# A change to a kernel

A Trainium2 kernel in Tile for eight cores. Each change is traced through the code before it is run; then its result is given, and at the end why.

## The inputs

From the reference program:

~~~python
kernel_name = 'mk_early_fusion_d1_tok_img512_r4_9b5503'
~~~

The reference program's inputs, by name, type and shape, before any split over the cores:

~~~text
x: bfloat16 [16, 3, 224, 224]
txt: bfloat16 [16, 128, 128]
L0_tok_W_main: bfloat16 [64, 768]
L0_tok_b_main: bfloat16 [64]
L0_tok_W_sx: bfloat16 [16, 768]
L0_tok_b_sx: bfloat16 [16]
L0_tok_W_sy: bfloat16 [16, 768]
L0_tok_b_sy: bfloat16 [16]
L0_tok_ln_g: bfloat16 [128]
L0_tok_ln_b: bfloat16 [128]
L0_attn_Wq: bfloat16 [128, 128]
L0_attn_Wk: bfloat16 [128, 128]
L0_attn_Wv: bfloat16 [128, 128]
L0_attn_gn_weight: bfloat16 [128]
L0_attn_gn_bias: bfloat16 [128]
L0_ffn_gate_w: bfloat16 [8, 128]
L0_ffn_w1: bfloat16 [8, 512, 128]
L0_ffn_w2: bfloat16 [8, 128, 512]
L0_ffn_w3: bfloat16 [8, 512, 128]
L0_ffn_sw1: bfloat16 [512, 128]
L0_ffn_sw2: bfloat16 [128, 512]
~~~

## The kernel

This version passes the check below.

~~~python
import numpy as np
import concourse.bass as bass
import concourse.tile as tile
from concourse import mybir
from concourse.libnrt import (
    PhysicalAddress,
    get_dma_mask_from_physical,
    logical_to_physical_core_id,
)
DT = mybir.dt
F32, F32R, BF16, FP16 = DT.float32, DT.float32r, DT.bfloat16, DT.float16
ACTF = mybir.ActivationFunctionType
ALU = mybir.AluOpType
AX = mybir.AxisListType
EPS = 1e-5
S = 324
NI = 196
CK = [(0, 98), (98, 98), (196, 128)]
CAP = 192
HC = 96
NSLOT = 8 * CAP
GROUP = [list(range(8))]
_ALL8 = ("core_a", "core_b", "hbm")
def input_shard_spec():
    return {
        "x": (_ALL8, None, None, None),
        "txt": (_ALL8, None, None),
        "L0_ffn_w1": (_ALL8, None, None),
        "L0_ffn_w2": (_ALL8, None, None),
        "L0_ffn_w3": (_ALL8, None, None),
    }
def _tables():
    D = 128
    sv = (np.arange(0, D, 2, dtype=np.float64) + 0.4 * D) / (1.4 * D)
    sc = sv[None] ** (np.arange(S)[:, None] / 512.0)
    fr = 1.0 / 10000.0 ** (np.arange(64) / 64.0)
    ang = np.arange(S)[:, None] * fr[None]
    sin = np.repeat(np.sin(ang) * sc, 2, -1)
    cos = np.repeat(np.cos(ang) * sc, 2, -1)
    sin[:, 0::2] *= -1.0
    dec = np.broadcast_to(0.9 ** np.arange(S)[None, :], (128, S))
    p = np.arange(128)
    gavg = (p[:, None] // 16 == p[None, :] // 16) / 16.0
    ident = np.eye(128)
    vdec = np.stack([0.9 ** -(float(s0) + p) for s0, _ in CK], 1)
    phi = ((p % 64 < 48) & (p % 16 >= 8)).astype(float)[:, None]
    plo = ((p % 64 < 48) & (p % 16 < 8)).astype(float)[:, None]
    even = ((p // 16) % 2 == 0).astype(float)[:, None]
    prow = np.stack([p + float(HC) * k for k in range(16)], 1)
    valid = np.stack([(p < CK[j % 3][1]).astype(float) for j in range(6)], 1)
    a1 = np.concatenate([phi, plo, even, 1 - even, prow, valid, vdec, ident - 1.0 / 128, ident - gavg, gavg, ident], 1).astype(np.float32)
    a2 = np.concatenate([cos.T, sin.T, dec], 1).astype(np.float32)
    cmask = (p[:, None] <= p[None, :]).astype(float)
    bdiag = (p[:, None] // 16 == p[None, :] // 16).astype(float)
    lstrict = (p[:, None] < p[None, :]).astype(float)
    b = np.concatenate([cmask, bdiag, lstrict], 1).astype(np.float32)
    iota = np.broadcast_to(np.arange(NSLOT)[None, :], (128, NSLOT)).astype(np.float16)
    return a1, a2, b, iota, np.eye(128).astype(np.float16)
def kernel(tc, ins, outs):
    import ml_dtypes
    nc = tc.nc
    out = outs[0]
    ta1, ta2, tb, tiota, tid16 = _tables()
    d_a1 = nc.inline_tensor(ta1, name="tab_a1")
    d_a2 = nc.inline_tensor(ta2, name="tab_a2")
    d_b = nc.inline_tensor(tb.astype(ml_dtypes.bfloat16), name="tab_b")
    d_idb = nc.inline_tensor(np.eye(128).astype(ml_dtypes.bfloat16), name="tab_idb")
    d_iota = nc.inline_tensor(tiota, name="tab_iota")
    d_id16 = nc.inline_tensor(tid16, name="tab_id16")
    from contextlib import ExitStack
    with ExitStack() as st:
        P = st.enter_context(tc.tile_pool(name="p", bufs=1))
        W2 = st.enter_context(tc.tile_pool(name="w2", bufs=2))
        R = st.enter_context(tc.tile_pool(name="r", bufs=6, space=bass.MemoryType.PSUM))
        FP = st.enter_context(tc.tile_pool(name="fp", bufs=1, space=bass.MemoryType.PSUM))
        est = ExitStack()
        E = est.enter_context(tc.tile_pool(name="e", bufs=1))
        def bank(dtype=F32, n=512):
            return R.tile([128, n], dtype, name="bk", tag="bk")
        nc.scalar.preload_act_table_set("natural_log_exp_and_others")
        X = E.tile([128, 14, 224], BF16, name="X")
        WN = E.tile([96, 4, 16, 16], BF16, name="WN")
        IDB_ = P.tile([128, 128], BF16, name="IDB")
        IDB = IDB_[:]
        A1 = P.tile([128, ta1.shape[1]], F32, name="A1")
        A2 = P.tile([128, 3, S], F32, name="A2")
        B_ = P.tile([128, 384], BF16, name="B_")
        txt = P.tile([128, 2, 128], BF16, name="txt")
        nc.vector.memset(WN[:, 3, :, :], 0.0)
        def loadx(eng, b, c):
            eng.dma_start(X[64 * b + 16 * c : 64 * b + 16 * c + 16, :, :], ins["x"][b, c].rearrange("(n p) w -> p n w", p=16))
        nc.sync.dma_start(IDB_[:], d_idb[:, :])
        nc.scalar.dma_start(WN[0:64, 0:3], ins["L0_tok_W_main"][:, :].rearrange("o (c p q) -> o c p q", c=3, p=16))
        nc.scalar.dma_start(WN[64:80, 0:3], ins["L0_tok_W_sx"][:, :].rearrange("o (c p q) -> o c p q", c=3, p=16))
        wsy = ins["L0_tok_W_sy"][:, :].rearrange("o (c p q) -> o c p q", c=3, p=16)
        for k in range(2):
            nc.scalar.dma_start(WN[80:96, 0:3, 8 * k : 8 * k + 8], wsy[:, :, 8 - 8 * k : 16 - 8 * k])
        nc.sync.dma_start(A1[:], d_a1[:, :])
        for c in range(3):
            loadx(nc.sync, 0, c)
        nc.gpsimd.dma_start(txt[:], ins["txt"][:, :, :].rearrange("b t d -> t b d"))
        for c in range(3):
            loadx(nc.gpsimd if c else nc.scalar, 1, c)
        nc.sync.dma_start(A2[:], d_a2[:, :].rearrange("p (a s) -> p a s", a=3))
        rows5 = E.tile([5, 128], BF16, name="rows5")
        for name, row, lo, hi in [
            ("L0_tok_b_main", 0, 0, 64),
            ("L0_tok_b_sx", 0, 64, 80),
            ("L0_tok_b_sx", 0, 80, 96),
            ("L0_tok_b_sy", 0, 96, 112),
            ("L0_tok_b_sy", 0, 112, 128),
            ("L0_tok_ln_g", 1, 0, 128),
            ("L0_tok_ln_b", 2, 0, 128),
            ("L0_attn_gn_weight", 3, 0, 128),
            ("L0_attn_gn_bias", 4, 0, 128),
        ]:
            nc.sync.dma_start(rows5[row : row + 1, lo:hi], ins[name][:].rearrange("(o p) -> o p", o=1))
        qkv = P.tile([128, 3, 128], BF16, name="qkv")
        for i, nm in ((1, "L0_attn_Wk"), (0, "L0_attn_Wq"), (2, "L0_attn_Wv")):
            nc.gpsimd.dma_start(qkv[:, i, :], ins[nm][:, :])
        nc.sync.dma_start(B_[:], d_b[:, :])
        w1n = E.tile([128, 4, 128], BF16, name="w1n")
        w3n = E.tile([128, 4, 128], BF16, name="w3n")
        w2n = E.tile([128, 512], BF16, name="w2n")
        nc.gpsimd.dma_start(w1n[:], ins["L0_ffn_w1"][0].rearrange("(c p) d -> p c d", p=128))
        nc.gpsimd.dma_start(w3n[:], ins["L0_ffn_w3"][0].rearrange("(c p) d -> p c d", p=128))
        nc.gpsimd.dma_start(w2n[:], ins["L0_ffn_w2"][0])
        gw = P.tile([8, 128], BF16, name="gw")
        nc.sync.dma_start(gw[:], ins["L0_ffn_gate_w"][:, :])
        s1n = E.tile([128, 4, 128], BF16, name="s1n")
        s2n = E.tile([128, 512], BF16, name="s2n")
        nc.sync.dma_start(s1n[:], ins["L0_ffn_sw1"][:, :].rearrange("(c p) d -> p c d", p=128))
        nc.sync.dma_start(s2n[:], ins["L0_ffn_sw2"][:, :])
        iota = P.tile([128, NSLOT], FP16, name="iota")
        nc.sync.dma_start(iota[:], d_iota[:, :])
        id16 = P.tile([128, 128], FP16, name="id16")
        nc.sync.dma_start(id16[:], d_id16[:, :])
        PHI, PLO, EVEN, ODD = (A1[:, i : i + 1] for i in range(4))
        PROW = A1[:, 4:20]
        VALID = A1[:, 20:26]
        VDEC = A1[:, 26:29]
        CEN, CGR, GAVG, ID32 = (A1[:, 29 + 128 * i : 29 + 128 * i + 128] for i in range(4))
        CMASK, BDIAG, LSTR = (B_[:, 128 * i : 128 * i + 128] for i in range(3))
        onesr = P.tile([128, 128], F32R, name="onesr")
        ones32 = P.tile([128, 128], F32, name="ones32")
        nc.vector.memset(ones32[:], 1.0 / 128.0)
        nc.vector.tensor_copy(onesr[:], ones32[:])
        onesb = P.tile([128, 128], BF16, name="onesb")
        nc.vector.memset(onesb[:], 1.0)
        epsc = P.tile([128, 1], F32, name="epsc")
        nc.vector.memset(epsc[:], EPS)
        U = E.tile([128, 16, 128], BF16, name="U")
        XS = E.tile([128, 16, 32], BF16, name="XS")
        YS = E.tile([128, 32, 32], BF16, name="YS")
        nc.vector.memset(U[:, :, 64:96], 0.0)
        nc.vector.memset(XS[:], 0.0)
        nc.vector.memset(YS[:], 0.0)
        VX = P.tile([128, 6, 288], F32, name="VX")
        nc.gpsimd.memset(VX[:].rearrange("p a b -> p (a b)"), 0.0)
        class Stream:
            pass
        def mkstream(name, n, nb, b0, s0, chunks):
            s = Stream()
            s.name, s.n, s.nb, s.b0, s.s0, s.chunks = name, n, nb, b0, s0, chunks
            for t, dt in (("HT", F32), ("XH", BF16), ("XL", BF16), ("KN", F32), ("Q", F32), ("QE", F32), ("QO", F32)):
                setattr(s, t, P.tile([128, n], dt, name=f"{t}_{name}"))
            return s
        ST = mkstream("t", 256, 2, 0, NI, [(0, 128, 0, 2), (128, 128, 1, 2)])
        SI = [mkstream(f"i{b}", NI, 1, b, 0, [(0, 98, b, 0), (98, 98, b, 1)]) for b in range(2)]
        def rows(s, name, dtype=F32, k=1):
            nm = f"{name}_{'t' if s is ST else 'i'}"
            return W2.tile([128, k * s.n], dtype, name=nm, tag=nm, bufs=1 if s is ST else 2)
        def rstd(dst, var):
            nc.scalar.activation(dst, var, ACTF.Ln, bias=epsc[:])
            nc.scalar.activation(dst, dst, ACTF.Exp, scale=-0.5)
        def var_rstd(s, sq, avg):
            vp = bank()
            nc.tensor.matmul(vp[:, 0 : s.n], avg, sq[:], start=True, stop=True)
            rs = rows(s, "rs")
            rstd(rs[:], vp[:, 0 : s.n])
            return rs
        def front(s, src, bc):
            n = s.n
            cp = bank()
            nc.tensor.matmul(cp[:, 0:n], CEN, src, start=True, stop=True)
            sq = rows(s, "sq", F32R)
            if bc is None:
                nc.scalar.activation(sq[:], cp[:, 0:n], ACTF.Square)
            else:
                nc.scalar.activation(sq[:], cp[:, 0:n], ACTF.Square, bias=bc)
            yield
            rs = var_rstd(s, sq, onesr[:])
            x = rows(s, "x")
            if bc is None:
                nc.vector.tensor_tensor(x[:], cp[:, 0:n], rs[:], ALU.mult)
            else:
                nc.vector.scalar_tensor_tensor(x[:], cp[:, 0:n], bc, rs[:], ALU.add, ALU.mult)
            nc.vector.tensor_copy(s.XH[:], x[:])
            nc.gpsimd.tensor_tensor(s.XL[:], x[:], s.XH[:], ALU.subtract)
            yield
            pk, pq, pv = bank(), bank(), bank()
            for pp, i in ((pk, 1), (pq, 0)):
                for a, w in enumerate((qkv[:, i, :], qkvs[:, i, :])):
                    for xx in (s.XH, s.XL):
                        nc.tensor.matmul(pp[:, a * n : a * n + n], w, xx[:], start=(xx is s.XH), stop=(xx is s.XL), skip_group_check=True)
            for k, (c0, m, b, ci) in enumerate(s.chunks):
                for xx in (s.XH, s.XL):
                    nc.tensor.matmul(pv[0:m, 128 * k : 128 * k + 128], xx[:, c0 : c0 + m], qkv[:, 2, :], start=(xx is s.XH), stop=(xx is s.XL), skip_group_check=True)
            cs = A2[:, 0:2, s.s0 : s.s0 + n // s.nb]
            if s.nb == 2:
                cs = cs.unsqueeze(2).to_broadcast([128, 2, 2, 128])
            def split(ap):
                if s.nb == 2:
                    return ap.rearrange("p (a b t) -> p a b t", a=2, b=2)
                return ap.rearrange("p (a t) -> p a t", a=2)
            abk = rows(s, "abk", k=2)
            nc.vector.tensor_tensor(split(abk[:]), split(pk[:, 0 : 2 * n]), cs, ALU.mult)
            abq = rows(s, "abq", k=2)
            nc.vector.tensor_tensor(split(abq[:]), split(pq[:, 0 : 2 * n]), cs, ALU.mult)
            s.R = rows(s, "r")
            nc.gpsimd.tensor_tensor(s.R[:], abq[:, 0:n], abq[:, n : 2 * n], ALU.add)
            yield
            kc = bank()
            nc.tensor.matmul(kc[:, 0:n], CGR, abk[:, 0:n], start=True, stop=False)
            nc.tensor.matmul(kc[:, 0:n], CGR, abk[:, n : 2 * n], start=False, stop=True)
            ksq = rows(s, "sq", F32R)
            nc.scalar.activation(ksq[:], kc[:, 0:n], ACTF.Square)
            yield
            krs = var_rstd(s, ksq, gavr[:])
            nc.vector.scalar_tensor_tensor(s.KN[:], kc[:, 0:n], bias32[:, 3:4], krs[:], ALU.mult, ALU.mult)
            nc.gpsimd.tensor_scalar(s.KN[:], s.KN[:], 1.0, bias32[:, 4:5], ALU.mult, ALU.add)
            for k, (c0, m, b, ci) in enumerate(s.chunks):
                vt = VX[0:m, 3 * b + ci, :].rearrange("p (r x) -> p r x", r=2)[:, :, 0:128].rearrange("p r (g h) -> p r g h", g=4)[:, :, :, 0:16]
                nc.scalar.activation(vt, pv[0:m, 128 * k : 128 * k + 128].rearrange("p (g r h) -> p r g h", g=4, r=2), ACTF.Copy, scale=VDEC[0:m, ci : ci + 1])
            yield
        def query(s):
            q = rows(s, "qs")
            nc.scalar.activation(q[:], s.R[:], ACTF.Silu)
            dec = A2[:, 2, s.s0 : s.s0 + s.n // s.nb]
            if s.nb == 2:
                nc.vector.tensor_tensor(s.Q[:].rearrange("p (b t) -> p b t", b=2), q[:].rearrange("p (b t) -> p b t", b=2), dec.unsqueeze(1).to_broadcast([128, 2, 128]), ALU.mult)
            else:
                nc.vector.tensor_tensor(s.Q[:], q[:], dec, ALU.mult)
            nc.gpsimd.tensor_scalar(s.QE[:], s.Q[:], EVEN, 1.0, ALU.mult, ALU.mult)
            nc.gpsimd.tensor_scalar(s.QO[:], s.Q[:], ODD, 1.0, ALU.mult, ALU.mult)
        ops = [FP.tile([128, 512], F32, name=f"op{b}", tag=f"fp{b}") for b in range(2)]
        zb = P.tile([128, 128], BF16, name="zb")
        nc.vector.memset(zb[:], 0.0)
        zx = P.tile([1, 384], BF16, name="zx")
        nc.vector.memset(zx[:], 0.0)
        def clear(ap, n):
            nc.tensor.matmul(ap[:, 0:n], zb[0:1, :], zx[:, 0:n], start=True, stop=False, skip_group_check=True)
        def residual(s, c0, m, b, ci):
            s0 = CK[ci][0]
            for xx in (s.XH, s.XL):
                nc.tensor.matmul(ops[b][:, s0 : s0 + m], IDB, xx[:, c0 : c0 + m], start=False, stop=False, skip_group_check=True)
        def scores(s):
            nm = f"sc_{'t' if s is ST else 'i'}"
            m = s.chunks[0][1]
            sc = W2.tile([128, 4, 4, m], F32, name=nm, tag=nm, bufs=1 if s is ST else 2)
            sps = [bank() for _ in range(4)]
            for k, (c0, _, _, _) in enumerate(s.chunks):
                for par, qq in enumerate((s.QE, s.QO)):
                    o = (2 * k + par) * m
                    for g in range(4):
                        nc.tensor.matmul(
                            sps[g][0:m, o : o + m], s.KN[32 * g : 32 * g + 32, c0 : c0 + m], qq[32 * g : 32 * g + 32, c0 : c0 + m],
                            start=True, stop=True, skip_group_check=True,
                        )
            for g in range(4):
                nc.vector.tensor_tensor(
                    sc[0:m, g, :, :],
                    sps[g][0:m, 0 : 4 * m].rearrange("p (k s) -> p k s", k=4),
                    CMASK[0:m, 0:m].unsqueeze(1).to_broadcast([m, 4, m]),
                    ALU.mult,
                )
            return sc
        def attend(sc, k, m, b, ci, last):
            s0 = CK[ci][0]
            for par in range(2):
                for g in range(4):
                    nc.tensor.matmul(
                        ops[b][32 * g : 32 * g + 32, s0 : s0 + m],
                        VX[0:m, 3 * b + ci, 128 * par + 32 * g : 128 * par + 32 * g + 32],
                        sc[0:m, g, 2 * k + par, :],
                        start=False, stop=(last and par == 1), skip_group_check=True,
                    )
        def states(b):
            s = SI[b]
            ktp = bank()
            for k in range(2):
                nc.tensor.transpose(ktp[0:98, 128 * k : 128 * k + 128], s.KN[:, 98 * k : 98 * k + 98], ID32)
            kt = rows(s, "kt", k=2)
            nc.scalar.copy(kt[0:98, 0:256], ktp[0:98, 0:256])
            stp = bank()
            def vfull(ci):
                return VX[0:98, 3 * b + ci, :].rearrange("p (r x) -> p r x", r=2)[:, :, 0:128].rearrange("p r (g h) -> p g r h", g=4)[:, :, :, 0:16]
            for k in range(2):
                for j in range(k + 1):
                    nc.tensor.matmul(stp[:, 128 * k : 128 * k + 128], kt[0:98, 128 * j : 128 * j + 128], vfull(j), start=(j == 0), stop=(j == k))
            ss = W2.tile([128, 2, 128], F32, name="ss", tag="ss")
            nc.vector.tensor_tensor(ss[:], stp[:, 0:256].rearrange("p (k d) -> p k d", k=2), BDIAG.unsqueeze(1).to_broadcast([128, 2, 128]), ALU.mult)
            return ss
        def cross(ss, s, c0, m, b, ci):
            s0 = CK[ci][0]
            for g in range(4):
                nc.tensor.matmul(
                    ops[b][32 * g : 32 * g + 32, s0 : s0 + m],
                    ss[:, ci - 1, 32 * g : 32 * g + 32],
                    s.Q[:, c0 : c0 + m],
                    start=False, stop=True, skip_group_check=True,
                )
        for b in range(2):
            tp = bank()
            nc.tensor.matmul(tp[:, 0:128], txt[:, b, :], IDB, start=True, stop=True)
            nc.scalar.copy(ST.HT[:, 128 * b : 128 * b + 128], tp[:, 0:128])
        WQ = E.tile([96, 16, 2, 64], BF16, name="WQ")
        wsrc = WN[:].rearrange("o c p q -> o q (c p)")
        for dup in range(2):
            nc.vector.tensor_copy(WQ[:, 0:8, dup, :], wsrc[:, 0:8, :])
            nc.scalar.copy(WQ[:, 8:16, dup, :], wsrc[:, 8:16, :])
        qkvs = P.tile([128, 2, 128], BF16, name="qkvs")
        for i in (1, 0):
            nc.gpsimd.tensor_copy(qkvs[:, i, 0::2], qkv[:, i, 1::2])
            nc.gpsimd.tensor_copy(qkvs[:, i, 1::2], qkv[:, i, 0::2])
        gavr = P.tile([128, 128], F32R, name="gavr")
        nc.gpsimd.tensor_copy(gavr[:], GAVG)
        tft = front(ST, ST.HT[:], None)
        next(tft)
        for k in range(2):
            tp = bank(BF16, 1024)
            tv = tp[:, 0:768].rearrange("p (q o) -> p q o", q=8)
            for i in range(8):
                nc.tensor.transpose(tv[:, i, :], WQ[:, 8 * k + i, :, :].rearrange("o a b -> o (a b)"), IDB_[0:96, 0:96])
            sx, sy = tv[:, :, 64:80], tv[:, :, 80:96]
            q0 = 8 * k
            nc.vector.tensor_copy(U[:, q0 : q0 + 8, 0:64], tv[:, :, 0:64])
            if k == 0:
                nc.vector.tensor_copy(U[:, 8:16, 64:80], sx)
                nc.scalar.copy(XS[:, 8:16, 16:32], sx)
            else:
                nc.vector.tensor_copy(U[:, 0:8, 80:96], sx)
                nc.scalar.copy(XS[:, 0:8, 0:16], sx)
            nc.vector.tensor_scalar(U[:, q0 : q0 + 8, 96:112], sy, PHI, None, ALU.mult)
            nc.vector.tensor_scalar(U[:, q0 : q0 + 8, 112:128], sy, PLO, None, ALU.mult)
            nc.scalar.activation(YS[:, q0 : q0 + 8, 0:16], sy, ACTF.Copy, scale=PLO)
            nc.scalar.activation(YS[:, 16 + q0 : 24 + q0, 16:32], sy, ACTF.Copy, scale=PHI)
        bias32 = P.tile([128, 8], F32, name="bias32")
        next(tft)
        tk = [bank(), bank()]
        def win(b, nh0, nh1, nw0, nw1, q):
            return X[64 * b : 64 * b + 48, nh0:nh1, 16 * nw0 + q : 16 * (nw1 - 1) + q + 1 : 16]
        def tko(b, lo, hi, nh0, nh1, nw0, nw1):
            return tk[b][lo:hi, 0:NI].rearrange("p (n w) -> p n w", n=14)[:, nh0:nh1, nw0:nw1]
        def tokenize(q):
            for b in range(2):
                nc.tensor.matmul(tko(b, 0, 128, 0, 14, 0, 14), U[64 * b : 64 * b + 48, q, :], win(b, 0, 14, 0, 14, q), start=(q == 0), stop=False, skip_group_check=True)
            last = q == 15
            for b in range(2):
                pr = slice(64 * b, 64 * b + 48)
                if q < 8:
                    nc.tensor.matmul(tko(b, 64, 96, 0, 14, 0, 13), XS[pr, q, :], win(b, 0, 14, 1, 14, q), start=False, stop=False, skip_group_check=True)
                else:
                    nc.tensor.matmul(tko(b, 64, 96, 0, 14, 1, 14), XS[pr, q, :], win(b, 0, 14, 0, 13, q), start=False, stop=last, skip_group_check=True)
                nc.tensor.matmul(tko(b, 96, 128, 0, 13, 0, 14), YS[pr, q, :], win(b, 1, 14, 0, 14, q), start=False, stop=False, skip_group_check=True)
                nc.tensor.matmul(tko(b, 96, 128, 1, 14, 0, 14), YS[pr, 16 + q, :], win(b, 0, 13, 0, 14, q), start=False, stop=last, skip_group_check=True)
        for q in range(8):
            tokenize(q)
        tp = bank()
        nc.tensor.matmul(tp[:, 0:5], rows5[:], IDB_[0:5, 0:5], start=True, stop=True)
        nc.vector.tensor_copy(bias32[:, 0:5], tp[:, 0:5])
        tp = bank()
        nc.tensor.matmul(tp[:, 0:1], CEN, bias32[:, 2:3], start=True, stop=True)
        nc.vector.tensor_copy(bias32[:, 5:6], tp[:, 0:1])
        next(tft)
        for q in range(8, 16):
            tokenize(q)
        next(tft)
        wmine = E.tile([128, 1536], BF16, name="wmine")
        for g, wsb in enumerate([w1n[:].rearrange("p c d -> p (c d)"), w3n[:].rearrange("p c d -> p (c d)"), w2n[:]]):
            tp = bank(BF16, 1024)
            for c in range(4):
                nc.tensor.transpose(tp[:, 128 * c : 128 * c + 128], wsb[:, 128 * c : 128 * c + 128], IDB)
            nc.scalar.copy(wmine[:, 512 * g : 512 * g + 512], tp[:, 0:512])
        WE = P.tile([128, 8, 1536], BF16, name="WE")
        with tc.collective(replica_groups=GROUP, shared_outs=[WE[:]], sems=1) as cc:
            inc = cc.remote_dma_broadcast_einops(WE[:], wmine[:], remote_sem=cc.sems[0], repeat="R p f -> S p R f")
            cc.wait_inc(cc.sems[0], inc, acquire=[WE[:]])
        z = [None, None]
        def tokln(s):
            b = s.b0
            t = rows(s, "t")
            nc.vector.tensor_scalar(t[:], tk[b][:, 0:NI], bias32[:, 0:1], None, ALU.add)
            cp = bank()
            nc.tensor.matmul(cp[:, 0:NI], CEN, t[:], start=True, stop=True)
            sq = rows(s, "sq", F32R)
            nc.scalar.activation(sq[:], cp[:, 0:NI], ACTF.Square)
            yield
            rs = var_rstd(s, sq, onesr[:])
            z[b] = rows(s, "z")
            nc.vector.scalar_tensor_tensor(z[b][:], cp[:, 0:NI], bias32[:, 1:2], rs[:], ALU.mult, ALU.mult)
            nc.gpsimd.tensor_scalar(s.HT[:], z[b][:], 1.0, bias32[:, 2:3], ALU.mult, ALU.add)
            yield
        g0, g1 = tokln(SI[0]), tokln(SI[1])
        next(g0)
        next(g1)
        next(tft)
        next(g0)
        next(g1)
        sw1T = P.tile([128, 512], BF16, name="sw1T")
        sw2T = P.tile([128, 512], BF16, name="sw2T")
        for dst, wsb in ((sw1T, s1n[:].rearrange("p c d -> p (c d)")), (sw2T, s2n[:])):
            tp = bank(BF16, 1024)
            for c in range(4):
                nc.tensor.transpose(tp[:, 128 * c : 128 * c + 128], wsb[:, 128 * c : 128 * c + 128], IDB)
            nc.scalar.copy(dst[:], tp[:, 0:512])
        est.close()
        L = st.enter_context(tc.tile_pool(name="l", bufs=1, reuse_waits="tile"))
        f0 = front(SI[0], z[0][:], bias32[:, 5:6])
        f1 = front(SI[1], z[1][:], bias32[:, 5:6])
        for _ in range(3):
            next(f0)
            next(f1)
        for _ in range(2):
            next(f0)
            next(f1)
        for s in (SI[0], SI[1], ST):
            query(s)
        nc.scalar.preload_act_table_set("natural_log_exp_and_others")
        gsum = P.tile([8, 1], F32, name="gsum")
        gc = P.tile([8, 128], F32, name="gc")
        gT = P.tile([128, 8], F32, name="gT")
        nc.vector.tensor_reduce(gsum[:], gw[:], AX.X, ALU.add)
        nc.vector.tensor_scalar(gsum[:], gsum[:], 1.0 / 128.0, None, ALU.mult)
        nc.vector.tensor_scalar(gc[:], gw[:], gsum[:], None, ALU.subtract)
        tp = bank()
        nc.tensor.transpose(tp[:, 0:8], gc[:], ID32[0:8, 0:8])
        nc.vector.tensor_copy(gT[:], tp[:, 0:8])
        H2 = [P.tile([128, S], F32, name=f"H2_{b}") for b in range(2)]
        X2 = P.tile([128, 2, S], BF16, name="X2")
        sc_t = [None, None]
        for b in range(2):
            s = SI[b]
            clear(ops[b], S)
            for ch in s.chunks:
                residual(s, *ch)
            residual(ST, *ST.chunks[b])
        sst = [None, None]
        for b in range(2):
            sst[b] = states(b)
        for b in range(2):
            s = SI[b]
            sc = scores(s)
            attend(sc, 0, 98, b, 0, True)
            cross(sst[b], s, *s.chunks[1])
            attend(sc, 1, 98, b, 1, True)
            nc.vector.scalar_tensor_tensor(H2[b][:, 0:NI], ops[b][:, 0:NI], 0.0, s.HT[:], ALU.max, ALU.add)
        sct = scores(ST)
        for b in range(2):
            cross(sst[b], ST, *ST.chunks[b])
            attend(sct, b, 128, b, 2, True)
            nc.vector.scalar_tensor_tensor(H2[b][:, NI:S], ops[b][:, NI:S], 0.0, ST.HT[:, 128 * b : 128 * b + 128], ALU.max, ALU.add)
        lg = bank()
        x2r = P.tile([128, 6, 128], BF16, name="x2r")
        for b in range(2):
            for ci, (s0, n) in enumerate(CK):
                j = 3 * b + ci
                nc.tensor.matmul(lg[:, 8 * j : 8 * j + 8], H2[b][:, s0 : s0 + 128], gT[:], start=True, stop=True)
        def ln2(b):
            cp = bank()
            nc.tensor.matmul(cp[:, 0:S], CEN, H2[b][:], start=True, stop=True)
            sq = W2.tile([128, S], F32R, name="sq2", tag="sq2")
            nc.scalar.activation(sq[:], cp[:, 0:S], ACTF.Square)
            vp = bank()
            nc.tensor.matmul(vp[:, 0:S], onesr[:], sq[:], start=True, stop=True)
            rs = W2.tile([128, S], F32, name="rs2", tag="rs2")
            rstd(rs[:], vp[:, 0:S])
            nc.vector.tensor_tensor(X2[:, b, :], cp[:, 0:S], rs[:], ALU.mult)
            xp = bank(BF16, 1024)
            for ci, (s0, n) in enumerate(CK):
                nc.tensor.transpose(xp[:, 128 * ci : 128 * ci + 128], X2[:, b, s0 : s0 + 128], IDB)
            nc.scalar.copy(x2r[:, 3 * b : 3 * b + 3, :], xp[:, 0:384].rearrange("p (a d) -> p a d", a=3))
        for b in range(2):
            ln2(b)
        lgv = lg[:, 0:48].rearrange("p (j e) -> p j e", e=8)
        def small(name, shape, dtype=F32):
            return P.tile(shape, dtype, name=name)
        mx = small("mx", [128, 6])
        nc.vector.tensor_reduce(mx[:], lgv, AX.X, ALU.max)
        oh = small("oh", [128, 6, 8])
        nc.vector.tensor_tensor(oh[:], lgv, mx[:].unsqueeze(2).to_broadcast([128, 6, 8]), ALU.is_ge)
        pri = small("pri", [128, 8])
        for e in range(8):
            nc.vector.memset(pri[:, e : e + 1], float(8 - e))
        nc.vector.tensor_tensor(oh[:], oh[:], pri[:].unsqueeze(1).to_broadcast([128, 6, 8]), ALU.mult)
        nc.vector.tensor_reduce(mx[:], oh[:], AX.X, ALU.max)
        nc.vector.tensor_tensor(mx[:], mx[:], VALID, ALU.mult)
        ohb = small("ohb", [128, 6, 8], BF16)
        nc.vector.tensor_tensor(ohb[:], pri[:].unsqueeze(1).to_broadcast([128, 6, 8]), mx[:].unsqueeze(2).to_broadcast([128, 6, 8]), ALU.is_equal)
        rk = bank()
        nc.tensor.matmul(rk[:, 0:48], LSTR, ohb[:].rearrange("p j e -> p (j e)"), start=True, stop=False)
        for j in range(5):
            nc.tensor.matmul(
                rk[:, 8 * (j + 1) : 48].rearrange("p (j e) -> p j e", e=8),
                onesb[:],
                ohb[:, j : j + 1, :].to_broadcast([128, 5 - j, 8]),
                start=False,
                stop=(j == 4),
            )
        rkv = rk[:, 0:48].rearrange("p (j e) -> p j e", e=8)
        ok = small("ok", [128, 6, 8])
        nc.vector.scalar_tensor_tensor(ok[:], rkv, float(CAP), ohb[:], ALU.is_lt, ALU.mult)
        base = small("base", [128, 8])
        for e in range(8):
            nc.vector.memset(base[:, e : e + 1], float(e * CAP + 1))
        sl = small("sl", [128, 6, 8])
        nc.vector.tensor_tensor(sl[:], rkv, base[:].unsqueeze(1).to_broadcast([128, 6, 8]), ALU.add)
        nc.vector.tensor_tensor(sl[:], sl[:], ok[:], ALU.mult)
        slot = small("slot", [128, 6])
        nc.vector.tensor_reduce(slot[:], sl[:], AX.X, ALU.add)
        nc.vector.tensor_scalar(slot[:], slot[:], -1.0, None, ALU.add)
        xs = L.tile([128, NSLOT], BF16, name="xs")
        PM = [L.tile([128, NSLOT], FP16, name=f"PM{j}") for j in range(6)]
        x2h = P.tile([128, 6, 128], FP16, name="x2h")
        nc.gpsimd.tensor_copy(x2h[:], x2r[:])
        for j in range(6):
            nc.vector.tensor_scalar(PM[j][:], iota[:], slot[:, j : j + 1], None, ALU.is_equal)
        for m in range(3):
            gp = bank()
            for j in range(6):
                nc.tensor.matmul(gp[:], x2r[:, j, :], PM[j][:, 512 * m : 512 * m + 512], start=(j == 0), stop=(j == 5))
            nc.scalar.copy(xs[:, 512 * m : 512 * m + 512], gp[:])
        slb = P.tile([128, 6, 128], FP16, name="slb")
        nc.vector.tensor_copy(slb[:], slot[:].unsqueeze(2).to_broadcast([128, 6, 128]))
        srow = P.tile([96, 2, S], FP16, name="srow")
        for b in range(2):
            rp = bank()
            for ci, (s0, n) in enumerate(CK):
                nc.tensor.matmul(rp[0:96, s0 : s0 + n], slb[0:n, 3 * b + ci, 0:96], id16[0:n, 0:n], start=True, stop=True)
            nc.scalar.copy(srow[:, b, :], rp[0:96, 0:S])
        PT = L.tile([96, 16, 2 * S], FP16, name="PT")
        gt = L.tile([128, 4, 2 * S], BF16, name="gt")
        for c in range(4):
            for b in range(2):
                gp = bank()
                nc.tensor.matmul(gp[:, 0:S], sw1T[:, 128 * c : 128 * c + 128], X2[:, b, :], start=True, stop=True)
                nc.scalar.activation(gt[:, c, S * b : S * b + S], gp[:, 0:S], ACTF.Gelu)
        fpt = [FP.tile([128, 512], F32, name=f"fq{b}", tag=f"fp{b}") for b in range(2)]
        fp = [fpt[b][0:108, 0:384].rearrange("p (j d) -> p j d", j=3) for b in range(2)]
        for b in range(2):
            clear(fpt[b], 384)
        recv = P.tile([108, 8, 2, 384], BF16, name="recv")
        nc.gpsimd.memset(recv[:].rearrange("p a b c -> p (a b c)").bitcast(F32), 0.0)
        for b in range(2):
            for j in range(3):
                nc.tensor.matmul(fp[b][:, j, :], H2[b][:, j::3], ID32, start=False, stop=False, skip_group_check=True)
                for c in range(4):
                    nc.tensor.matmul(fp[b][:, j, :], gt[:, c, S * b + j : S * b + S : 3], sw2T[:, 128 * c : 128 * c + 128], start=False, stop=False, skip_group_check=True)
        ys = P.tile([96, 16, 128], BF16, name="ys")
        def scatter(e):
            for b in range(2):
                for j in range(3):
                    for kk in (2 * e, 2 * e + 1):
                        nc.tensor.matmul(fp[b][:, j, :], PT[:, kk, S * b + j : S * b + S : 3], ys[:, kk, :], start=False, stop=(kk == 15), skip_group_check=True)
        for e in range(8):
            hT = W2.tile([128, 4, CAP], BF16, name="hT", tag="hT")
            xe = xs[:, CAP * e : CAP * e + CAP]
            for hf in range(2):
                p1, p3 = bank(), bank()
                for i in range(2):
                    c = 2 * hf + i
                    nc.tensor.matmul(p1[:, CAP * i : CAP * i + CAP], WE[:, e, 128 * c : 128 * c + 128], xe, start=True, stop=True)
                for i in range(2):
                    c = 2 * hf + i
                    nc.tensor.matmul(p3[:, CAP * i : CAP * i + CAP], WE[:, e, 512 + 128 * c : 512 + 128 * c + 128], xe, start=True, stop=True)
                sg = W2.tile([128, 2 * CAP], BF16, name="sg", tag="sg")
                nc.scalar.activation(sg[:], p1[:, 0 : 2 * CAP], ACTF.Silu)
                nc.vector.tensor_tensor(hT[:, 2 * hf : 2 * hf + 2, :].rearrange("p a s -> p (a s)"), p3[:, 0 : 2 * CAP], sg[:], ALU.mult)
            yp = bank()
            for hf in range(2):
                for c in range(4):
                    nc.tensor.matmul(yp[0:96, 128 * hf : 128 * hf + 128], hT[:, c, HC * hf : HC * hf + HC], WE[:, e, 1024 + 128 * c : 1024 + 128 * c + 128], start=(c == 0), stop=(c == 3))
            nc.scalar.copy(ys[:, 2 * e : 2 * e + 2, :], yp[0:96, 0:256].rearrange("p (a d) -> p a d", a=2))
            for hf in range(2):
                nc.vector.tensor_scalar(PT[:, 2 * e + hf, :], srow[:].rearrange("p b s -> p (b s)"), PROW[0:96, 2 * e + hf : 2 * e + hf + 1], None, ALU.is_equal)
            if e:
                scatter(e - 1)
        fin = [P.tile([108, 3, 128], BF16, name=f"fin{b}") for b in range(2)]
        scatter(7)
        for b in range(2):
            nc.scalar.copy(fin[b][:], fp[b])
        ov = out[:, :, :].rearrange("(r b) (p j) d -> p r b (j d)", b=2, j=3)
        for b in range(2):
            nc.sync.dma_start(ov[:, 0, b, :], fin[b][:].rearrange("p j d -> p (j d)"))
        with tc.collective(replica_groups=GROUP, shared_outs=[recv[:]], sems=2) as cc:
            for arm in tc.SwitchCoreId([mybir.EngineType.Pool]):
                r = arm.logical % 8
                base_l = arm.logical - r
                phys = [logical_to_physical_core_id(base_l + i, arm.node_id_4, trn_type="TRN2") for i in range(8)]
                pa = PhysicalAddress.from_phys(phys[0], node_id=arm.node_id_4)
                if r:
                    m = get_dma_mask_from_physical(arm.pa.phys, phys[0])
                    for b in range(2):
                        cc.remote_dma(recv[:, r, b, :], fin[b][:].rearrange("p j d -> p (j d)"), remote_sem=cc.sems[b], pid=pa.pnc, routing_id=pa.rid, dma_engine_mask=m)
                else:
                    cc.wait_entry_barrier(synchronizes=[recv[:]])
                    tot = sum(bin(get_dma_mask_from_physical(phys[i], phys[0])).count("1") for i in range(1, 8))
                    for b in range(2):
                        cc.wait_inc(cc.sems[b], tot, acquire=[recv[:, :, b, :]])
        for b in range(2):
            nc.sync.dma_start(ov[:, 1:8, b, :], recv[:, 1:8, b, :])
~~~

## The check

Each version is built for the chip and then run in the instruction-level simulator with its race detector on. The run must end, and the outputs must be finite and agree with the reference within bounds. A version can fail by a data race, a semaphore race, a deadlock, NaN or inf, wrong values, a read of memory that it has not written, or a refusal by the build. The simulator fills memory that was never written with NaN and refuses most reads of bytes that still belong to an earlier tile. Tile gives a tile its slot at its first write; tiles of one tag take their slots in the order in which the code first writes them, while other ready work may be reordered; a deadlock over slots is found when the kernel is built.

## Change 1, to the kernel above

~~~diff
--- before.py
+++ after.py
@@ -17,7 +17,7 @@
 NI = 196
 CK = [(0, 98), (98, 98), (196, 128)]
 CAP = 192
-HC = 96
+NCK = (8 * CAP) // 128
 NSLOT = 8 * CAP
 GROUP = [list(range(8))]
 _ALL8 = ("core_a", "core_b", "hbm")
@@ -46,7 +46,7 @@
     phi = ((p % 64 < 48) & (p % 16 >= 8)).astype(float)[:, None]
     plo = ((p % 64 < 48) & (p % 16 < 8)).astype(float)[:, None]
     even = ((p // 16) % 2 == 0).astype(float)[:, None]
-    prow = np.stack([p + float(HC) * k for k in range(16)], 1)
+    prow = np.stack([p + 128.0 * k for k in range(16)], 1)
     valid = np.stack([(p < CK[j % 3][1]).astype(float) for j in range(6)], 1)
     a1 = np.concatenate([phi, plo, even, 1 - even, prow, valid, vdec, ident - 1.0 / 128, ident - gavg, gavg, ident], 1).astype(np.float32)
     a2 = np.concatenate([cos.T, sin.T, dec], 1).astype(np.float32)
@@ -77,7 +77,7 @@
         E = est.enter_context(tc.tile_pool(name="e", bufs=1))
         def bank(dtype=F32, n=512):
             return R.tile([128, n], dtype, name="bk", tag="bk")
-        nc.scalar.preload_act_table_set("natural_log_exp_and_others")
+        st.enter_context(tc.manual_schedule(engines={mybir.EngineType.Activation}))
         X = E.tile([128, 14, 224], BF16, name="X")
         WN = E.tile([96, 4, 16, 16], BF16, name="WN")
         IDB_ = P.tile([128, 128], BF16, name="IDB")
@@ -89,12 +89,13 @@
         nc.vector.memset(WN[:, 3, :, :], 0.0)
         def loadx(eng, b, c):
             eng.dma_start(X[64 * b + 16 * c : 64 * b + 16 * c + 16, :, :], ins["x"][b, c].rearrange("(n p) w -> p n w", p=16))
-        nc.sync.dma_start(IDB_[:], d_idb[:, :])
-        nc.scalar.dma_start(WN[0:64, 0:3], ins["L0_tok_W_main"][:, :].rearrange("o (c p q) -> o c p q", c=3, p=16))
+        nc.sync.dma_start(WN[0:64, 0:3], ins["L0_tok_W_main"][:, :].rearrange("o (c p q) -> o c p q", c=3, p=16))
         nc.scalar.dma_start(WN[64:80, 0:3], ins["L0_tok_W_sx"][:, :].rearrange("o (c p q) -> o c p q", c=3, p=16))
         wsy = ins["L0_tok_W_sy"][:, :].rearrange("o (c p q) -> o c p q", c=3, p=16)
         for k in range(2):
             nc.scalar.dma_start(WN[80:96, 0:3, 8 * k : 8 * k + 8], wsy[:, :, 8 - 8 * k : 16 - 8 * k])
+        nc.scalar.preload_act_table_set("natural_log_exp_and_others")
+        nc.sync.dma_start(IDB_[:], d_idb[:, :])
         nc.sync.dma_start(A1[:], d_a1[:, :])
         for c in range(3):
             loadx(nc.sync, 0, c)
@@ -141,6 +142,11 @@
         VDEC = A1[:, 26:29]
         CEN, CGR, GAVG, ID32 = (A1[:, 29 + 128 * i : 29 + 128 * i + 128] for i in range(4))
         CMASK, BDIAG, LSTR = (B_[:, 128 * i : 128 * i + 128] for i in range(3))
+        zw = P.tile([128, 512], BF16, name="zw")
+        nc.vector.memset(zw[:], 0.0)
+        warm = bank()
+        for _ in range(14):
+            nc.tensor.matmul(warm[:], zw[:, 0:128], zw[:], start=True, stop=True)
         onesr = P.tile([128, 128], F32R, name="onesr")
         ones32 = P.tile([128, 128], F32, name="ones32")
         nc.vector.memset(ones32[:], 1.0 / 128.0)
@@ -219,6 +225,9 @@
             nc.vector.tensor_tensor(split(abq[:]), split(pq[:, 0 : 2 * n]), cs, ALU.mult)
             s.R = rows(s, "r")
             nc.gpsimd.tensor_tensor(s.R[:], abq[:, 0:n], abq[:, n : 2 * n], ALU.add)
+            for k, (c0, m, b, ci) in enumerate(s.chunks):
+                vt = VX[0:m, 3 * b + ci, :].rearrange("p (r x) -> p r x", r=2)[:, :, 0:128].rearrange("p r (g h) -> p r g h", g=4)[:, :, :, 0:16]
+                nc.scalar.activation(vt, pv[0:m, 128 * k : 128 * k + 128].rearrange("p (g r h) -> p r g h", g=4, r=2), ACTF.Copy, scale=VDEC[0:m, ci : ci + 1])
             yield
             kc = bank()
             nc.tensor.matmul(kc[:, 0:n], CGR, abk[:, 0:n], start=True, stop=False)
@@ -229,9 +238,6 @@
             krs = var_rstd(s, ksq, gavr[:])
             nc.vector.scalar_tensor_tensor(s.KN[:], kc[:, 0:n], bias32[:, 3:4], krs[:], ALU.mult, ALU.mult)
             nc.gpsimd.tensor_scalar(s.KN[:], s.KN[:], 1.0, bias32[:, 4:5], ALU.mult, ALU.add)
-            for k, (c0, m, b, ci) in enumerate(s.chunks):
-                vt = VX[0:m, 3 * b + ci, :].rearrange("p (r x) -> p r x", r=2)[:, :, 0:128].rearrange("p r (g h) -> p r g h", g=4)[:, :, :, 0:16]
-                nc.scalar.activation(vt, pv[0:m, 128 * k : 128 * k + 128].rearrange("p (g r h) -> p r g h", g=4, r=2), ACTF.Copy, scale=VDEC[0:m, ci : ci + 1])
             yield
         def query(s):
             q = rows(s, "qs")
@@ -244,12 +250,8 @@
             nc.gpsimd.tensor_scalar(s.QE[:], s.Q[:], EVEN, 1.0, ALU.mult, ALU.mult)
             nc.gpsimd.tensor_scalar(s.QO[:], s.Q[:], ODD, 1.0, ALU.mult, ALU.mult)
         ops = [FP.tile([128, 512], F32, name=f"op{b}", tag=f"fp{b}") for b in range(2)]
-        zb = P.tile([128, 128], BF16, name="zb")
-        nc.vector.memset(zb[:], 0.0)
-        zx = P.tile([1, 384], BF16, name="zx")
-        nc.vector.memset(zx[:], 0.0)
         def clear(ap, n):
-            nc.tensor.matmul(ap[:, 0:n], zb[0:1, :], zx[:, 0:n], start=True, stop=False, skip_group_check=True)
+            nc.tensor.matmul(ap[:, 0:n], zw[0:1, 0:128], zw[0:1, 0:n], start=True, stop=False, skip_group_check=True)
         def residual(s, c0, m, b, ci):
             s0 = CK[ci][0]
             for xx in (s.XH, s.XL):
@@ -325,8 +327,6 @@
             nc.gpsimd.tensor_copy(qkvs[:, i, 1::2], qkv[:, i, 0::2])
         gavr = P.tile([128, 128], F32R, name="gavr")
         nc.gpsimd.tensor_copy(gavr[:], GAVG)
-        tft = front(ST, ST.HT[:], None)
-        next(tft)
         for k in range(2):
             tp = bank(BF16, 1024)
             tv = tp[:, 0:768].rearrange("p (q o) -> p q o", q=8)
@@ -346,15 +346,25 @@
             nc.scalar.activation(YS[:, q0 : q0 + 8, 0:16], sy, ACTF.Copy, scale=PLO)
             nc.scalar.activation(YS[:, 16 + q0 : 24 + q0, 16:32], sy, ACTF.Copy, scale=PHI)
         bias32 = P.tile([128, 8], F32, name="bias32")
-        next(tft)
+        tp = bank()
+        nc.tensor.matmul(tp[:, 0:5], rows5[:], IDB_[0:5, 0:5], start=True, stop=True)
+        nc.vector.tensor_copy(bias32[:, 0:5], tp[:, 0:5])
+        tp = bank()
+        nc.tensor.matmul(tp[:, 0:1], CEN, bias32[:, 2:3], start=True, stop=True)
+        nc.vector.tensor_copy(bias32[:, 5:6], tp[:, 0:1])
+        for _ in front(ST, ST.HT[:], None):
+            pass
+        query(ST)
+        nc.scalar.preload_act_table_set("natural_log_exp_and_others")
         tk = [bank(), bank()]
         def win(b, nh0, nh1, nw0, nw1, q):
             return X[64 * b : 64 * b + 48, nh0:nh1, 16 * nw0 + q : 16 * (nw1 - 1) + q + 1 : 16]
         def tko(b, lo, hi, nh0, nh1, nw0, nw1):
             return tk[b][lo:hi, 0:NI].rearrange("p (n w) -> p n w", n=14)[:, nh0:nh1, nw0:nw1]
-        def tokenize(q):
+        for q in range(16):
             for b in range(2):
                 nc.tensor.matmul(tko(b, 0, 128, 0, 14, 0, 14), U[64 * b : 64 * b + 48, q, :], win(b, 0, 14, 0, 14, q), start=(q == 0), stop=False, skip_group_check=True)
+        for q in range(16):
             last = q == 15
             for b in range(2):
                 pr = slice(64 * b, 64 * b + 48)
@@ -364,24 +374,12 @@
                     nc.tensor.matmul(tko(b, 64, 96, 0, 14, 1, 14), XS[pr, q, :], win(b, 0, 14, 0, 13, q), start=False, stop=last, skip_group_check=True)
                 nc.tensor.matmul(tko(b, 96, 128, 0, 13, 0, 14), YS[pr, q, :], win(b, 1, 14, 0, 14, q), start=False, stop=False, skip_group_check=True)
                 nc.tensor.matmul(tko(b, 96, 128, 1, 14, 0, 14), YS[pr, 16 + q, :], win(b, 0, 13, 0, 14, q), start=False, stop=last, skip_group_check=True)
-        for q in range(8):
-            tokenize(q)
-        tp = bank()
-        nc.tensor.matmul(tp[:, 0:5], rows5[:], IDB_[0:5, 0:5], start=True, stop=True)
-        nc.vector.tensor_copy(bias32[:, 0:5], tp[:, 0:5])
-        tp = bank()
-        nc.tensor.matmul(tp[:, 0:1], CEN, bias32[:, 2:3], start=True, stop=True)
-        nc.vector.tensor_copy(bias32[:, 5:6], tp[:, 0:1])
-        next(tft)
-        for q in range(8, 16):
-            tokenize(q)
-        next(tft)
         wmine = E.tile([128, 1536], BF16, name="wmine")
         for g, wsb in enumerate([w1n[:].rearrange("p c d -> p (c d)"), w3n[:].rearrange("p c d -> p (c d)"), w2n[:]]):
             tp = bank(BF16, 1024)
             for c in range(4):
                 nc.tensor.transpose(tp[:, 128 * c : 128 * c + 128], wsb[:, 128 * c : 128 * c + 128], IDB)
-            nc.scalar.copy(wmine[:, 512 * g : 512 * g + 512], tp[:, 0:512])
+            nc.vector.tensor_copy(wmine[:, 512 * g : 512 * g + 512], tp[:, 0:512])
         WE = P.tile([128, 8, 1536], BF16, name="WE")
         with tc.collective(replica_groups=GROUP, shared_outs=[WE[:]], sems=1) as cc:
             inc = cc.remote_dma_broadcast_einops(WE[:], wmine[:], remote_sem=cc.sems[0], repeat="R p f -> S p R f")
@@ -404,7 +402,6 @@
         g0, g1 = tokln(SI[0]), tokln(SI[1])
         next(g0)
         next(g1)
-        next(tft)
         next(g0)
         next(g1)
         sw1T = P.tile([128, 512], BF16, name="sw1T")
@@ -413,7 +410,7 @@
             tp = bank(BF16, 1024)
             for c in range(4):
                 nc.tensor.transpose(tp[:, 128 * c : 128 * c + 128], wsb[:, 128 * c : 128 * c + 128], IDB)
-            nc.scalar.copy(dst[:], tp[:, 0:512])
+            nc.vector.tensor_copy(dst[:], tp[:, 0:512])
         est.close()
         L = st.enter_context(tc.tile_pool(name="l", bufs=1, reuse_waits="tile"))
         f0 = front(SI[0], z[0][:], bias32[:, 5:6])
@@ -424,7 +421,7 @@
         for _ in range(2):
             next(f0)
             next(f1)
-        for s in (SI[0], SI[1], ST):
+        for s in SI:
             query(s)
         nc.scalar.preload_act_table_set("natural_log_exp_and_others")
         gsum = P.tile([8, 1], F32, name="gsum")
@@ -471,17 +468,19 @@
             nc.tensor.matmul(cp[:, 0:S], CEN, H2[b][:], start=True, stop=True)
             sq = W2.tile([128, S], F32R, name="sq2", tag="sq2")
             nc.scalar.activation(sq[:], cp[:, 0:S], ACTF.Square)
+            yield
             vp = bank()
             nc.tensor.matmul(vp[:, 0:S], onesr[:], sq[:], start=True, stop=True)
             rs = W2.tile([128, S], F32, name="rs2", tag="rs2")
             rstd(rs[:], vp[:, 0:S])
             nc.vector.tensor_tensor(X2[:, b, :], cp[:, 0:S], rs[:], ALU.mult)
+            yield
             xp = bank(BF16, 1024)
             for ci, (s0, n) in enumerate(CK):
                 nc.tensor.transpose(xp[:, 128 * ci : 128 * ci + 128], X2[:, b, s0 : s0 + 128], IDB)
             nc.scalar.copy(x2r[:, 3 * b : 3 * b + 3, :], xp[:, 0:384].rearrange("p (a d) -> p a d", a=3))
-        for b in range(2):
-            ln2(b)
+        for _ in zip(ln2(0), ln2(1)):
+            pass
         lgv = lg[:, 0:48].rearrange("p (j e) -> p j e", e=8)
         def small(name, shape, dtype=F32):
             return P.tile(shape, dtype, name=name)
@@ -532,38 +531,32 @@
             nc.scalar.copy(xs[:, 512 * m : 512 * m + 512], gp[:])
         slb = P.tile([128, 6, 128], FP16, name="slb")
         nc.vector.tensor_copy(slb[:], slot[:].unsqueeze(2).to_broadcast([128, 6, 128]))
-        srow = P.tile([96, 2, S], FP16, name="srow")
+        srow = P.tile([128, 2, S], FP16, name="srow")
         for b in range(2):
             rp = bank()
             for ci, (s0, n) in enumerate(CK):
-                nc.tensor.matmul(rp[0:96, s0 : s0 + n], slb[0:n, 3 * b + ci, 0:96], id16[0:n, 0:n], start=True, stop=True)
-            nc.scalar.copy(srow[:, b, :], rp[0:96, 0:S])
-        PT = L.tile([96, 16, 2 * S], FP16, name="PT")
+                nc.tensor.matmul(rp[:, s0 : s0 + n], slb[0:n, 3 * b + ci, :], id16[0:n, 0:n], start=True, stop=True)
+            nc.scalar.copy(srow[:, b, :], rp[:, 0:S])
+        PT = L.tile([128, NCK, 2 * S], FP16, name="PT")
+        for kk in range(NCK):
+            nc.vector.tensor_scalar(PT[:, kk, :], srow[:].rearrange("p b s -> p (b s)"), PROW[:, kk : kk + 1], None, ALU.is_equal)
         gt = L.tile([128, 4, 2 * S], BF16, name="gt")
         for c in range(4):
             for b in range(2):
                 gp = bank()
                 nc.tensor.matmul(gp[:, 0:S], sw1T[:, 128 * c : 128 * c + 128], X2[:, b, :], start=True, stop=True)
                 nc.scalar.activation(gt[:, c, S * b : S * b + S], gp[:, 0:S], ACTF.Gelu)
-        fpt = [FP.tile([128, 512], F32, name=f"fq{b}", tag=f"fp{b}") for b in range(2)]
-        fp = [fpt[b][0:108, 0:384].rearrange("p (j d) -> p j d", j=3) for b in range(2)]
-        for b in range(2):
-            clear(fpt[b], 384)
+        fp = [FP.tile([128, 512], F32, name=f"fq{b}", tag=f"fp{b}") for b in range(2)]
         recv = P.tile([108, 8, 2, 384], BF16, name="recv")
         nc.gpsimd.memset(recv[:].rearrange("p a b c -> p (a b c)").bitcast(F32), 0.0)
         for b in range(2):
-            for j in range(3):
-                nc.tensor.matmul(fp[b][:, j, :], H2[b][:, j::3], ID32, start=False, stop=False, skip_group_check=True)
-                for c in range(4):
-                    nc.tensor.matmul(fp[b][:, j, :], gt[:, c, S * b + j : S * b + S : 3], sw2T[:, 128 * c : 128 * c + 128], start=False, stop=False, skip_group_check=True)
-        ys = P.tile([96, 16, 128], BF16, name="ys")
-        def scatter(e):
-            for b in range(2):
-                for j in range(3):
-                    for kk in (2 * e, 2 * e + 1):
-                        nc.tensor.matmul(fp[b][:, j, :], PT[:, kk, S * b + j : S * b + S : 3], ys[:, kk, :], start=False, stop=(kk == 15), skip_group_check=True)
-        for e in range(8):
-            hT = W2.tile([128, 4, CAP], BF16, name="hT", tag="hT")
+            for c in range(4):
+                nc.tensor.matmul(fp[b][:, 0:S], sw2T[:, 128 * c : 128 * c + 128], gt[:, c, S * b : S * b + S], start=(c == 0), stop=False, skip_group_check=True)
+        ys = P.tile([128, NCK, 128], BF16, name="ys")
+        hTs = [None] * 8
+        def expert(e):
+            hT = W2.tile([128, 4, CAP], BF16, name="hT", tag="hT", bufs=4)
+            hTs[e] = hT
             xe = xs[:, CAP * e : CAP * e + CAP]
             for hf in range(2):
                 p1, p3 = bank(), bank()
@@ -576,19 +569,33 @@
                 sg = W2.tile([128, 2 * CAP], BF16, name="sg", tag="sg")
                 nc.scalar.activation(sg[:], p1[:, 0 : 2 * CAP], ACTF.Silu)
                 nc.vector.tensor_tensor(hT[:, 2 * hf : 2 * hf + 2, :].rearrange("p a s -> p (a s)"), p3[:, 0 : 2 * CAP], sg[:], ALU.mult)
+        def down(i):
             yp = bank()
-            for hf in range(2):
+            for k, e, lo, m, po in ((0, 0, 0, 128, 0), (1, 0, 128, 64, 0), (1, 1, 0, 64, 64), (2, 1, 64, 128, 0)):
                 for c in range(4):
-                    nc.tensor.matmul(yp[0:96, 128 * hf : 128 * hf + 128], hT[:, c, HC * hf : HC * hf + HC], WE[:, e, 1024 + 128 * c : 1024 + 128 * c + 128], start=(c == 0), stop=(c == 3))
-            nc.scalar.copy(ys[:, 2 * e : 2 * e + 2, :], yp[0:96, 0:256].rearrange("p (a d) -> p a d", a=2))
-            for hf in range(2):
-                nc.vector.tensor_scalar(PT[:, 2 * e + hf, :], srow[:].rearrange("p b s -> p (b s)"), PROW[0:96, 2 * e + hf : 2 * e + hf + 1], None, ALU.is_equal)
-            if e:
-                scatter(e - 1)
+                    nc.tensor.matmul(yp[po : po + m, 128 * k : 128 * k + 128], hTs[2 * i + e][:, c, lo : lo + m], WE[:, 2 * i + e, 1024 + 128 * c : 1024 + 128 * c + 128], start=(c == 0), stop=(c == 3), skip_group_check=True)
+            nc.scalar.copy(ys[:, 3 * i : 3 * i + 3, :], yp[:, 0:384].rearrange("p (a d) -> p a d", a=3))
+        def scatter(i):
+            for kk in range(3 * i, 3 * i + 3):
+                for b in range(2):
+                    nc.tensor.matmul(fp[b][:, 0:S], ys[:, kk, :], PT[:, kk, S * b : S * b + S], start=False, stop=(kk == NCK - 1), skip_group_check=True)
+        for i in range(4):
+            expert(2 * i)
+            if i:
+                down(i - 1)
+            expert(2 * i + 1)
+            if i:
+                scatter(i - 1)
+        down(3)
+        scatter(3)
         fin = [P.tile([108, 3, 128], BF16, name=f"fin{b}") for b in range(2)]
-        scatter(7)
-        for b in range(2):
-            nc.scalar.copy(fin[b][:], fp[b])
+        for b in range(2):
+            oT = W2.tile([128, S], BF16, name="oT", tag="oT")
+            nc.vector.tensor_tensor(oT[:], fp[b][:, 0:S], H2[b][:], ALU.add)
+            tp = bank(BF16, 1024)
+            for j in range(3):
+                nc.tensor.transpose(tp[0:108, 128 * j : 128 * j + 128], oT[:, j::3], IDB)
+            nc.scalar.copy(fin[b][:].rearrange("p j d -> p (j d)"), tp[0:108, 0:384])
         ov = out[:, :, :].rearrange("(r b) (p j) d -> p r b (j d)", b=2, j=3)
         for b in range(2):
             nc.sync.dma_start(ov[:, 0, b, :], fin[b][:].rearrange("p j d -> p (j d)"))
~~~

### Trace

1. The diff in order.
   - `HC` goes and `NCK = 12` comes; `prow` steps by 128.
   - `tc.manual_schedule` is entered for Activation, the first table preload moves below the ACT DMAs, and the `WN[0:64]` load goes to SP.
   - `zw` [128, 512] and 14 matmuls into `warm` (tag `bk`, 6 slots) are added.
   - The `VX` copies in `front` move one stage up.
   - `zb` and `zx` go; `clear` reads `zw`.
   - `bias32` is filled earlier, the text `front` runs whole before `tk`, and tokenize becomes two loops.
   - The `wmine` and `sw1T`/`sw2T` copies go to DVE.
   - `ln2` becomes a generator driven by `zip`.
   - `srow`, `PT` and `ys` take 128 partitions and 12 chunks.
   - `fp` is now transposed, without the identity matmul.
   - `hT` gets `bufs=4`; `expert`, `down` and `scatter` are split.
   - The end adds `H2` and transposes through `oT`.

2. Chunk geometry: 8 × 192 = 1536 = 12 × 128, so slots 0..1535 match `prow` columns 0..11. Sixteen columns are still made, so the offset of `VALID` at 20 holds. `PROW[:, kk : kk + 1]` at kk = 11 is p + 1408, up to 1535. This closes.

3. Does the ACT program order block anything before tokenize? The text `front` now needs `bias32[:, 3:5]` only in its last stage. The code fills columns 0..4 and then column 5 just above `for _ in front(ST, ST.HT[:], None)`. `qkvs` and `gavr` are also written above it. `query(ST)` reads `s.R`, written in stage 3. Every producer precedes its reader in the code.

4. Moved `VX` copies: `pv` is filled just above them in the same stage and `VDEC` comes from `A1`. `VX` was memset over all its bytes. The copies still precede `scores`, `attend` and `states`. For slots, the image fronts take cp0, cp1, vp0, vp1, pk0, pq0, pv0, pk1, pq1, pv1, kc0, kc1, vp, vp. kc0 takes pk0's slot, whose reader `abk` is done; the later vp takes pv0's slot, whose readers now come earlier. This closes.

5. Tokenize: does splitting the loops break accumulation? For each b, `start=(q == 0)` is on the first `U` matmul covering all 128 rows and 196 columns. The 15 other `U` matmuls and then the `XS` and `YS` ones follow with `start=False`. They land on covered elements, and the two b are different banks. `tk` is followed by three `wmine` banks, then cp of `tokln` 0; cp of `tokln` 1 takes tk0's slot, which `t` of b = 0 has read. This closes.

6. `clear` with `zw[0:1, 0:128]` and `zw[0:1, 0:n]`, n = 324: `zw` is memset to zero and both operands start at partition 0. This closes. `warm` has no reader; its slot is free after its last matmul.

7. `ln2`: are all three parts run for both b? The lines are `for _ in zip(ln2(0), ln2(1)): pass`, and `ln2` has two bare `yield`s.
   - Trip 1: `next` on ln2(0) runs CEN matmul and Square for b = 0; `next` on ln2(1) does the same for b = 1. Both yield.
   - Trip 2: variance, `rstd` and `X2[:, 0, :]`, then the same for `X2[:, 1, :]`. Both yield.
   - Trip 3: `next` on ln2(0) runs `xp`, the three transposes and `nc.scalar.copy(x2r[:, 0:3, :], ...)`, then falls off the end and raises StopIteration. `zip` stops at the first exhausted iterator, so ln2(1) is never advanced a third time.

   The instructions for `xp` of b = 1 and the copy into `x2r[:, 3:6, :]` are thus never emitted.

8. Does any other line write `x2r[:, 3:6, :]`? The name is made by `x2r = P.tile([128, 6, 128], BF16, name="x2r")` and the only writer is that copy in `ln2`. There is no memset. The readers are `nc.gpsimd.tensor_copy(x2h[:], x2r[:])`, which takes all six chunks, and the gather `nc.tensor.matmul(gp[:], x2r[:, j, :], PM[j]...)` for j = 0..5. Both read j = 3, 4, 5. The tile's slot is given at the copy of chunks 0..2; the upper 768 bytes per partition are read unwritten. No schedule alters this, since the instructions do not exist.

   If the read were allowed, NaN would pass through `gp` into `xs`, then `hT`, `ys` and the output, because a zero in `PM` times NaN is still NaN.

9. `lg` slots with the remaining order: lg, cp0, cp1, vp0, vp1, xp0 are six tiles; `rk` is then the seventh and takes lg's slot. Its first matmul needs `ohb`, which depends on `mx` and `oh`, the readers of `lg`. No cycle comes from this.

10. Experts. `hT` has 4 buffers: expert(4) takes expert(0)'s slot, whose reader `down(0)` is issued at i = 1, between expert(2) and expert(3). Expert(6) takes expert(2)'s, read by `down(1)` at i = 2. This closes. In `down`, chunk 1 is expert 2i rows 128..191 at output partitions 0..63 and expert 2i+1 rows 0..63 at 64..127; chunk 2 is rows 64..191. That is 128 rows per chunk. The two groups of column block 1 occupy different quadrants, and the Trainium skill's PSUM page says `first_mm` clears bits only in the quadrants written, so neither clears the other. Each group also closes before the next in its quadrants opens.

11. Output side: `fp[b][:, 0:S]` gets `start=(c == 0)` once over 128 × 324 and then 12 scatter adds. The DVE add takes one PSUM input and `H2` from SBUF. `oT[:, j::3]` has 108 columns, transposed to rows 0..107. `fin` keeps its layout. This closes, and space hardly moves: `PT` falls from 20,736 to 15,552 bytes per partition, against small growth elsewhere.

12. Weighing: only step 7 fails, and it is certain. The first reads to meet it are the `x2h` copy and the gather, both of half a tile that no instruction writes. NaN in the output would be the later form of the same fault; the read of unwritten `x2r[:, 3:6, :]` comes first. The forecast is a refusal for reading unwritten memory.

Verdict before the run: it reads memory that it has not written, or goes out of bounds (chance of passing: 3 in 100).

### Result

The version read memory that it had not written, or went out of bounds.

~~~text
concourse.bass_interp.WorkerFailure: Worker process crashed during simulation: 1 (exit code 1), 2 (exit code 1), 3 (exit code 1), 4 (exit code 1), 5 (exit code 1), 6 (exit code 1), 7 (exit code 1), 8 (exit code 1)
Worker 1 raised RuntimeError: Attempt to read data for sbuf tensor x2r_832 (id: 109) accessed memory that's partially uninitialized
(The other workers' errors are in this exception's `raised`, and on stderr.)
~~~

## Trying a fix

Step 7 found this fault: the message's partially uninitialized `x2r_832` is the tile `x2r`, whose chunks 3..5 lack a writer. A repair has to run `ln2(1)`'s last part; a third `yield` does so and keeps the interleaving. No other printed generator is driven by `zip`.

~~~diff
--- before.py
+++ after.py
@@ -480,4 +480,5 @@
                 nc.tensor.transpose(xp[:, 128 * ci : 128 * ci + 128], X2[:, b, s0 : s0 + 128], IDB)
             nc.scalar.copy(x2r[:, 3 * b : 3 * b + 3, :], xp[:, 0:384].rearrange("p (a d) -> p a d", a=3))
+            yield
         for _ in zip(ln2(0), ln2(1)):
             pass
~~~

Trip 3 now yields for both b, and `zip` ends on trip 4 with nothing left to emit, so all six chunks of `x2r` are written. The new `xp` is the seventh `bk` tile from `lg` on, as in the passing kernel; the readers of `lg` do not need it, and the Activation order adds no cycle. Space is unchanged. The remaining risk is a fault in the expert or output rework that the crash hid; the geometry there closes. Chance of passing: 88 in 100.

The patched version passed the check.

The run confirms that all of `x2r` is now written before it is read; the patched version was not run on a chip. The patch cures the fault: the third `yield` lets the second generator reach its transposes and copy. It keeps the interleaving of the two images and the rest of the change. The driver could be mended instead, with a loop that runs until both generators have ended.

## Why change 1 failed

By Python's rule, `zip` stops at the first exhausted iterator and does not resume those after it. In the kernel before the change `ln2` was a plain function called for each b, so its last part ran both times.

A chip would be harmed too: the gather for the second image's tokens would use whatever bytes SBUF held. That is from the code; not run.

The trace in hindsight. The forecast was right. Step 7 decided it by running the generators for three trips, and step 8 holds with its single writer and its readers. Steps 4 and 10 also hold on a recount of their slots. Step 1 is wrong on two points that do not touch the fault. The `VX` copies move two stages up, from the fifth stage of `front` to the end of the third. The first table preload moves below the Activation loads of `WN` only; the Activation load made by `loadx(nc.gpsimd if c else nc.scalar, 1, c)` at c = 0 still follows it.

The patched version's pass settles the doubts closed in steps 5, 10 and 11 for the simulator. It does not test step 9's order as written: with the second `xp` emitted, that tile is the seventh and takes lg's place in the count, and `rk` is the eighth.

To carry over. When a function becomes a generator with work after its last `yield`, count the resumptions its driver makes: `zip` over equal-length generators leaves the tail of every one after the first unexecuted.
